# A change to a kernel

A Trainium2 kernel in raw Bass. Each change is traced through the code before it is run; then its result is given, and at the end why.

## The inputs

From the reference program:

~~~python
kernel_name = 'mk_gnn_resnorm_d4_gnn_r16_9bc49c'
~~~

The reference program's inputs, by name, type and shape:

~~~text
x: float32 [3125, 128]
src: int32 [50000]
dst: int32 [50000]
edge_attr_128: float32 [50000, 128]
edge_weight: float32 [50000]
L0_gnn_W1: float32 [128, 128]
L0_gnn_b1: float32 [128]
L0_gnn_W2: float32 [128, 128]
L0_gnn_b2: float32 [128]
L0_gnn_W3: float32 [128, 128]
L0_gnn_b3: float32 [128]
L1_gnn_weight_l: float32 [128, 128]
L1_gnn_weight_r: float32 [128, 128]
L1_gnn_att: float32 [1, 4, 32]
L1_gnn_bias: float32 [128]
L2_gnn_W_f: float32 [384, 128]
L2_gnn_b_f: float32 [128]
L2_gnn_W_s: float32 [384, 128]
L2_gnn_b_s: float32 [128]
L3_gnn_conv_W: float32 [10, 128, 128]
L3_gnn_conv_b: float32 [10, 128]
L3_gnn_ln_g: float32 [10, 128]
L3_gnn_ln_b: float32 [10, 128]
L3_gnn_res_W: float32 [128, 128]
L3_gnn_res_b: float32 [128]
L3_gnn_res_g: float32 [128]
L3_gnn_res_beta: float32 [128]
~~~

## The kernel

This version passes the check below. Parts that the changes do not touch are left out, as marked.

~~~python
import numpy as np
import concourse.bass as bass
from concourse import mybir
F32 = mybir.dt.float32
I32 = mybir.dt.int32
BF16 = mybir.dt.bfloat16
ALU = mybir.AluOpType
ACT = mybir.ActivationFunctionType
AX = mybir.AxisListType
N = 3125
E = 50000
D = 128
T = 125
NS = N // T
G = 6
NG = -(-N // G)
EB = 512
PARTS = 3
DJ = 25
ER = T
EC = E // ER
# ... lines 22 to 25 left out
class Order:
    def __init__(self, eng, sem):
        self.eng, self.sem, self.n, self.base = eng, sem, 0, 0
    def link(self, ins):
        ins.then_inc(self.sem, 1)
        self.n += 1
        self.eng.wait_ge(self.sem, self.base + self.n)
class Semaphores:
    def __init__(self, nc):
        self.nc, self.taken, self.c, self.stages = nc, [], {}, 0
    def take(self, name):
        self.taken.append(self.nc.alloc_semaphore(name))
        return self.taken[-1]
# ... lines 39 to 47 left out
def dram_scratch(nc):
    return {
        "edges": nc.dram_tensor("edge_list", [E + 128, 4], F32).ap(),
        "adj": nc.dram_tensor("adjacency", [NSP, 128, NS, BW], F32).ap(),
        "dinv": nc.dram_tensor("dinv_row", [N], F32).ap(),
        "h_r": nc.dram_tensor("gat_source_rows", [N, D], F32).ap(),
        "pair_dst": nc.dram_tensor("pair_dst_rows", [KP, 128], BF16).ap(),
        "breaks": nc.dram_tensor("segment_break_rows", [4, KP, 128], BF16).ap(),
        "p_src": nc.dram_tensor("gate_source_rows", [N, 2 * D], F32).ap(),
    }
def constants(nc, c):
    s_c = c["sems"].take("constants_step")
    with nc.Block() as block:
# ... lines 61 to 73 stand in the diff
            o.link(nc.gpsimd.affine_select(out=c["center_w"][:, :], in_=c["center_w"][:, :], compare_op=ALU.not_equal,
                                           fill=1.0 - 1.0 / D, base=0, pattern=[[-1, 128]], channel_multiplier=1))
GC = -(-NG // 128)
EL = 128 - G
NXQ = -(-NS // 4)
SUB = 3
BW = 450
GB = BW // G
NSP = -(-N // BW)
# ... lines 83 to 86 left out
UNITS = [[range(g, min(g + SUB, (b + 1) * GB - (NSP * GB - NG) * (ORDER[b] == NSP - 1)))
          for g in range(b * GB, (b + 1) * GB - (NSP * GB - NG) * (ORDER[b] == NSP - 1), SUB)] for b in range(NSP)]
def edge_lanes(nc, c, d, x_src, x_dst, x_w, x, columns):
    from contextlib import ExitStack
    with ExitStack() as ctx:
        def sb(name, shape, dt=F32):
# ... lines 93 to 107 stand in the diff
        group = sb("own_group_of_place", [128, GC])
        own = sb("own_group", [128, 2, GC])
        ind_i = sb("block_distance_i", [128, GC, NSP], I32)
        ind = sb("block_distance", [128, GC, NSP])
# ... lines 112 to 122 stand in the diff
        lanes = spare[:, 15 * EC:15 * EC + GC * 512].rearrange("p (k e w) -> p k e w", e=128, w=4)
        node_i = sb("self_member_i", [128, GC, G], I32)
        node = sb("self_node", [128, 2, GC, G])
        tile_i = sb("self_tile_i", [128, GC, G], I32)
# ... lines 127 to 135 stand in the diff
        left = sb("edges_left", [128, GC])
        left_over = sb("edges_left_over", [128, GC])
        extra = sb("extra_blocks", [128, GC])
        base = sb("extra_base", [128, GC])
# ... lines 140 to 147 left out
        (s_ld, s_ls, s_lw, s_pad, s_el, s_st, s_ask, s_thr, s_self, s_mask, s_wp, s_v, s_bl, s_cn, s_sr, s_sz, s_ex, s_sm, s_of, s_sh, s_bg,
         s_lt, s_tab, s_p, s_lx, s_xt, s_xc) = (c["sems"].take("lanes_" + n) for n in names)
        s_row = [c["sems"].take(f"search_row_gathered_{k}") for k in range(GC)]
        s_gl = [c["sems"].take(f"lanes_gathered_{k}") for k in range(GC)]
        s_fix = c["sems"].take("lanes_made_local")
        block = ctx.enter_context(nc.Block())
        @block.sync
        def _(sp):
            sp.dma_start(ei[:, 1, :], x_dst.rearrange("(p c) -> p c", p=ER)).then_inc(s_ld, 16)
# ... lines 157 to 174 left out
        def _(pool):
# ... lines 176 to 200 left out
            g.affine_select(out=c["group_steps"][:, k, :], in_=c["group_steps"][:, k, :], compare_op=ALU.not_equal, fill=1.0 - NSP * GB, base=-at, pattern=[[0, 128]],
                            channel_multiplier=1).then_inc(s_mask, 1)
# ... lines 203 to 247 left out
        def _(dve):
# ... lines 249 to 300 left out
            vec.scalar_tensor_tensor(v[:, :], base[:, :], -float(EL), start[:, :], ALU.mult, ALU.add).then_inc(s_of, 1)
            for k in range(GC):
                i = vec.tensor_scalar(begun[:, k, :], c["ramp"][:, 0:UO], base[:, k:k + 1], None, ALU.is_ge)
# ... lines 304 to 306 left out
            for k in range(GC):
                dve.wait_ge(s_gl[k], 16)
                vec.tensor_scalar(lanes[:, k, 0:EL, 1], lanes[:, k, 0:EL, 1], own[:, 1, k:k + 1], None, ALU.subtract).then_inc(s_fix, 1)
def build_adjacency(nc, c, d, stage):
    from contextlib import ExitStack
    with ExitStack() as ctx:
        def sb(name, shape, dt=F32):
            return ctx.enter_context(nc.sbuf_tensor(name, shape, dt))
# ... lines 315 to 322 stand in the diff
        xohr = sb("extra_source_onehot", [128, 128])
        xcell = sb("extra_weighted_cell", [128, CELLS])
        xsum = sb("extra_sum", [128, CELLS])
        steps = sb("extra_edge_ramp", [1, UO])
        e0r = sb("extra_first_edge_f", [1, UO])
        acc = ctx.enter_context(nc.psum_tensor("adjacency_sum", [128, BANKS, 512], F32))
# ... lines 329 to 332 left out
        (s_p, s_oh, s_mm, s_ev, s_om, s_oo, s_omm, s_oc, s_od, s_blk, s_loc, s_dg, s_xs, s_xp, s_xl, s_xv) = (c["sems"].take("build_" + n) for n in names)
        s_st = c["adj_stored"]
# ... lines 335 to 338 left out
        def bounds(eng, b):
            if b == 0:
                eng.wait_ge(s_xl, 1)
# ... lines 342 to 359 left out
                    g.tensor_scalar(xohr[:, 0:T], c["ramp"][:, 0:T], more[:, 0:1], None, ALU.is_equal)
                    wait_alone(pool, c, s_loc, i + 1)
                    g.tensor_scalar(xcell[:, :], c["ramp"][:, 0:CELLS], local[:, 0:1], more[:, 2:3], ALU.is_equal, ALU.mult).then_inc(s_oo, 1)
# ... lines 363 to 382 left out
                vec.tensor_tensor(ohr[:, k, 0:m, 0:T], c["ramp"][:, 0:T].unsqueeze(1).to_broadcast([128, m, T]),
                                  tab[:, 0, g0:g0 + m].unsqueeze(2).to_broadcast([128, m, T]), ALU.is_equal)
                for q, g in enumerate(u):
                    i = vec.tensor_scalar(cell[:, k, q, :], c["ramp"][:, 0:CELLS], tab[:, 1, g:g + 1], tab[:, 2, g:g + 1], ALU.is_equal, ALU.mult)
# ... lines 387 to 391 left out
                    vec.tensor_scalar(steps[:, :], c["ramp"][0:1, 0:UO], float(EL), float(EL), ALU.mult, ALU.add).then_inc(s_xv, 1)
# ... lines 393 to 464 left out
def degrees(nc, c, d, ly):
    from contextlib import ExitStack
    with ExitStack() as ctx:
        sb, pb = scope(nc, ctx)
# ... lines 469 to 475 left out
        s_d, s_v, s_a, s_in, s_n, s_t, s_c, s_st = (c["sems"].take("degree_" + n) for n in (
# ... lines 477 to 486 left out
        def _(act):
# ... lines 488 to 492 left out
            act.wait_ge(s_c, 1)
            act.dma_start(d["dinv"].rearrange("(s r) -> s r", r=T), c["dinv_rows"][:, :]).then_inc(s_st, 16)
            act.wait_ge(s_st, 16)
            act.dma_start(c["dinv_b"][:, :], d["dinv"].unsqueeze(0).to_broadcast([128, N])).then_inc(c["dinv_loaded"], 16)
# ... lines 497 to 508 left out
            o.link(vec.tensor_scalar(z[:, :], z[:, :], -0.5, 1.5, ALU.mult, ALU.add))
            o.link(vec.tensor_tensor(y[:, :], y[:, :], z[:, :], ALU.mult))
            vec.scalar_tensor_tensor(c["dinv_n"][:, :], deg[:, :], 0.0, y[:, :], ALU.is_gt, ALU.mult).then_inc(s_n, 1)
def shared_tensors(nc):
    def sb(name, shape, dt=F32):
# ... lines 514 to 520 stand in the diff
        "lane_passes": sb("pair_passes", [1, 2, KP]), "pair_tile": sb("pair_tile", [1, KP], I32), "pair_node": sb("pair_first_node_i", [1, KP], I32), "pair_edge": sb("pair_first_edge", [1, KP], I32),
        "dinv_n": sb("dinv_nodes", [T, NS]), "dinv_b": sb("dinv_all", [128, N]),
        "x_t": sb("x_t", [128, N]), "h_t": sb("h_t", [128, N]),
    }
# ... lines 525 to 532 left out
def scope(nc, stack):
    def sb(name, shape, dt=F32):
        return stack.enter_context(nc.sbuf_tensor(name, shape, dt))
    def pb(name, shape, dt=F32):
        return stack.enter_context(nc.psum_tensor(name, shape, dt))
    return sb, pb
NU = -(-E // 128)
UTL = -(-NU // 128)
# ... lines 541 to 543 left out
KP = NU + NS - 1
KP += -KP % 32
NPB = KP // PQ
KC = KP // 4
OUTSIDE = 4000
class EdgePath:
# ... lines 550 to 559 stand in the diff
        self.below = sb("units_below", [128, UTL, NS - 1])
        self.after = sb("pairs_up_to_tile", [NS - 1, 1])
        self.passed = sb("tile_passed", [NS - 1, KP])
        self.unit = sb("unit_of_pair", [128, KP])
        self.shift = sb("pair_first_node", [128, KP])
        self.work = sb("path_work", [128, 16 * 128])
        self.pick = self.work[:, 0:UTL * KP].rearrange("p (t k) -> p t k", t=UTL)
# ... lines 567 to 575 stand in the diff
                 "rows_copied", "rows_stored", "shifts_ready", "neighbours_found", "breaks_marked", "breaks_turned", "breaks_scaled", "breaks_along", "breaks_copied", "passes_turned")
        (self.s_ls, self.s_ld, self.s_pad, self.s_rm, self.s_p, self.s_v, self.s_bl, self.s_cn, self.s_ps, self.s_gr, self.s_pk, self.s_sf, self.s_pr,
         self.s_pd, self.s_dl, self.s_tr, self.s_tc, self.s_st, self.s_sh, self.s_nb, self.s_bm, self.s_bt, self.s_bs, self.s_ba, self.s_bc, self.s_pt) = (
            c["sems"].take("path_" + n) for n in names)
        self.o = None
    def loads(self, act):
        cut, mid = 128 * 128 * (UTL - 1), 128 * (E // 128)
        act.wait_ge(self.s_pad, 1)
        for row, x, sem in ((self.dst_i, self.x_dst, self.s_ld), (self.src_i, self.x_src, self.s_ls)):
            act.dma_start(row[:, 0:UTL - 1, :], x[0:cut].rearrange("(t p e) -> p t e", p=128, e=128)).then_inc(sem, 16)
            act.dma_start(row[0:FULL, UTL - 1, :], x[cut:mid].rearrange("(p e) -> p e", e=128)).then_inc(sem, 16)
            act.dma_start(row[FULL:FULL + 1, UTL - 1, 0:LAST], x[mid:E].unsqueeze(0)).then_inc(sem, 16)
    def stores(self, act, n):
        if n == 9:
            act.wait_ge(self.s_tc, 1)
            act.dma_start(self.d["pair_dst"].rearrange("(a k) e -> k a e", a=4), self.dstt[:, :, :]).then_inc(self.s_st, 16)
        if n == 11:
            act.wait_ge(self.s_bc, 1)
            act.dma_start(self.d["breaks"].rearrange("w (a k) e -> k w a e", a=4), self.broken[:, :, :, :]).then_inc(self.s_st, 16)
        if n == 13:
            act.wait_ge(self.s_st, 32)
# ... lines 597 to 614 left out
    def tensor(self, pe, n):
        nc, c, ps = self.nc, self.c, self.ps
        turned = ps[0:KC, 1:3, :].rearrange("k w (a e) -> k w a e", a=4)
        if n == 1:
            pe.wait_ge(self.s_bl, 1)
            for t in range(UTL):
                m = nc.tensor.matmul(ps[0:NS - 1, 0, 0:1], self.below[:, t, :], c["ones"][:, 0:1], start=t == 0, stop=t == UTL - 1)
            m.then_inc(self.s_cn, 1)
        if n == 3:
            pe.wait_ge(self.s_ps, 1)
            nc.tensor.matmul(ps[:, 1, 0:KP], c["ones"][0:NS - 1, :], self.passed[:, :], start=True, stop=True).then_inc(self.s_gr, 1)
        if n == 5:
            pe.wait_ge(self.s_pk, 1)
            for t in range(UTL):
                m = nc.tensor.matmul(ps[:, 2, 0:KP], self.dst_f[:, t, :], self.pick[:, t, :], start=t == 0, stop=t == UTL - 1)
            m.then_inc(self.s_pd, 1)
            pe.wait_ge(self.s_sf, 1)
            for t in range(UTL):
                m = nc.tensor.matmul(ps[:, 0, 0:KP], self.src_f[:, t, :], self.pick[:, t, :], start=t == 0, stop=t == UTL - 1)
            m.then_inc(self.s_pr, 1)
        if n == 7:
            pe.wait_ge(self.s_dl, 2)
            for a in range(4):
                m = nc.tensor.transpose(ps[0:KC, 1, a * 128:(a + 1) * 128], c["pair_dst"][:, a * KC:(a + 1) * KC], c["ident"][:, :])
            m.then_inc(self.s_tr, 1)
            pe.wait_ge(self.s_sh, 1)
            for w, k in enumerate((2, 0)):
                nc.tensor.matmul(ps[:, k, 0:KP], self.step[:, w, :], c["pair_dst"][:, :], start=True, stop=False)
                o, i = ((1, KP), (0, KP - 1)) if w == 0 else ((0, KP - 1), (1, KP))
                m = nc.tensor.matmul(ps[:, k, o[0]:o[1]], self.edge[:, w, :], c["pair_dst"][:, i[0]:i[1]], start=False, stop=True)
            m.then_inc(self.s_nb, 1)
        if n == 9:
            pe.wait_ge(self.s_tc, 1)
            pe.wait_ge(self.s_bm, 2)
            for w in range(2):
                for a in range(4):
                    m = nc.tensor.transpose(turned[:, w, a, :], self.differs[:, w, a * KC:(a + 1) * KC], c["ident"][:, :])
            m.then_inc(self.s_bt, 1)
        if n == 11:
            pe.wait_ge(self.s_bs, 1)
            pe.wait_ge(self.s_ba, 8)
            for w, e in ((0, 127), (1, 0)):
                for a in range(4):
                    m = nc.tensor.matmul(turned[0:1, w, a, 0:KC], self.breaks[:, 2 + w, a, e:e + 1], c["ident"][0:KC, 0:KC], start=True, stop=True)
            m.then_inc(self.s_pt, 1)
    def vector(self, dve, n):
        c, ps, vec, breaks = self.c, self.ps, self.nc.vector, self.breaks
# ... lines 662 to 673 left out
            vec.tensor_scalar(self.passed[:, :], c["ramp"][0:NS - 1, 0:KP], self.after[:, 0:1], None, ALU.is_ge).then_inc(self.s_ps, 1)
        if n == 4:
            dve.wait_ge(self.s_gr, 1)
            self.o.link(vec.tensor_tensor(self.unit[:, :], c["ramp"][:, 0:KP], ps[:, 1, 0:KP], ALU.subtract))
# ... lines 678 to 684 left out
        if n == 6:
# ... lines 686 to 688 left out
            vec.tensor_copy(c["pair_src"][:, :], ps[:, 0, 0:KP]).then_inc(self.s_dl, 1)
        if n == 8:
            dve.wait_ge(self.s_tr, 1)
            vec.tensor_copy(self.dstt[:, :, :].rearrange("k a e -> k (a e)"), ps[0:KC, 1, :]).then_inc(self.s_tc, 1)
            dve.wait_ge(self.s_nb, 1)
            for w, k in enumerate((2, 0)):
                vec.tensor_tensor(self.differs[:, w, :], ps[:, k, 0:KP], c["pair_dst"][:, :], ALU.not_equal).then_inc(self.s_bm, 1)
        if n == 10:
            dve.wait_ge(self.s_bt, 1)
            vec.tensor_scalar(breaks[:, 0:2, :, :].rearrange("k w a e -> k w (a e)"), ps[0:KC, 1:3, :], NEG, None, ALU.mult).then_inc(self.s_bs, 1)
# ... lines 699 to 703 left out
            vec.tensor_copy(self.broken[:, :, :, :], breaks[:, :, :, :]).then_inc(self.s_bc, 1)
        if n == 12:
            dve.wait_ge(self.s_pt, 1)
            vec.tensor_copy(c["lane_passes"][0:1, :, :].rearrange("o w (a k) -> o w a k", a=4), turned[0:1, :, :, 0:KC])
SPANS = [(k, min(BW, N - k)) for k in range(0, N, BW)]
READY = [[s for s in range(NS) if k < (s + 1) * T <= k + n] for k, n in SPANS]
# ... lines 710 to 715 stand in the diff
        self.tag, self.norm, self.weights, self.vectors = tag, norm, weights, vectors
        self.held = 0 if ring is None else HELD
        self.L = L = len(weights)
        self.nv = len(vectors)
        self.w = sb(tag + "_weights", [128, L, D])
        self.rows = sb(tag + "_vector_rows", [self.nv * L, D])
        self.ring = sb(tag + "_adjacency", [128, 2, NS, BW]) if ring is None else ring
        self.s_w = c["sems"].take(tag + "_weights_loaded")
        self.s_a = [c["sems"].take(f"{tag}_adjacency_loaded_{k}") for k in range(2)]
        self.loads = 16 * (L + sum(len(v) for v in vectors))
    def load(self, sp, d, n):
        sp.dma_start(self.ring[:, n % 2, :, :], d["adj"][n % NSP]).then_inc(self.s_a[n % 2], 16)
    def begin(self, eng, d):
        for l in range(self.L):
            eng.dma_start(self.w[:, l, :], self.weights[l]).then_inc(self.s_w, 16)
        for r, v in enumerate(self.vectors):
            for l in range(len(v)):
                eng.dma_start(self.rows[r * self.L + l:r * self.L + l + 1, :], v[l].unsqueeze(0)).then_inc(self.s_w, 16)
        for n in range(self.held, 2):
            self.load(eng, d, n)
class NormTail:
    def __init__(self, nc, c, ctx, tag, other, work=None):
        sb, _ = scope(nc, ctx)
        self.nc, self.c, self.other = nc, c, other
        work = sb(tag + "_work", [128, 3 * BW]) if work is None else work
        self.t = work[:, 0:2 * BW].rearrange("p (k c) -> p k c", k=2)
        self.sq = work[:, 2 * BW:3 * BW]
        self.eps = sb(tag + "_eps", [128, 1])
        (self.s_t, self.s_c, self.s_sq, self.s_vr, self.s_ln, self.s_dv, self.s_o, self.s_e) = (c["sems"].take(f"{tag}_{n}") for n in (
            "sum_ready", "centred", "squares_ready", "variance_ready", "log_ready", "deviation_ready", "out", "eps_ready"))
    def use(self, center, variance):
        self.center, self.variance = center, variance
    def tensor_center(self, pe, j):
        n = SPANS[j][1]
        pe.wait_ge(self.s_t, j + 1)
        if j >= 1:
            pe.wait_ge(self.s_o, j)
        self.nc.tensor.matmul(self.center[:, 0:n], self.c["center_w"][:, :], self.t[:, j % 2, 0:n], start=True, stop=True).then_inc(self.s_c, 1)
    def tensor_variance(self, pe, j):
        n = SPANS[j][1]
        pe.wait_ge(self.s_sq, j + 1)
        self.nc.tensor.matmul(self.variance[:, 0:n], self.c["mean_w"][:, :], self.sq[:, 0:n], start=True, stop=True).then_inc(self.s_vr, 1)
    def scalar(self, act, j):
        n = SPANS[j][1]
        sq = self.sq[:, 0:n]
        self.nc.scalar.preload_act_table_set(LOG_EXP)
        act.wait_ge(self.s_e, 1)
        act.wait_ge(self.s_c, j + 1)
        if j >= 1:
            act.wait_ge(self.s_o, j)
        self.nc.scalar.activation(sq, self.center[:, 0:n], ACT.Square).then_inc(self.s_sq, 1)
        act.wait_ge(self.s_vr, j + 1)
        self.nc.scalar.activation(sq, self.variance[:, 0:n], ACT.Ln, bias=self.eps[:, 0:1]).then_inc(self.s_ln, 1)
        act.wait_ge(self.s_ln, j + 1)
        self.nc.scalar.activation(sq, sq, ACT.Exp, scale=-0.5).then_inc(self.s_dv, 1)
    def vector(self, dve, j):
        c0, n = SPANS[j]
        if j == 0:
            self.nc.vector.memset(self.eps[:, :], EPS).then_inc(self.s_e, 1)
        self.nc.vector.tensor_tensor(self.t[:, j % 2, 0:n], self.other[:, c0:c0 + n], self.c["h_t"][:, c0:c0 + n], ALU.add).then_inc(self.s_t, 1)
        dve.wait_ge(self.s_dv, j + 1)
        self.nc.vector.tensor_tensor(self.c["x_t"][:, c0:c0 + n], self.center[:, 0:n], self.sq[:, 0:n], ALU.mult).then_inc(self.s_o, 1)
class NodesOut:
    def __init__(self, nc, c, ctx, norm, out):
        sb, _ = scope(nc, ctx)
        self.nc, self.c, self.norm, self.out = nc, c, norm, out
        self.rows = sb("out_nodes", [T, 2, WIDE, D])
        self.s_t, self.s_c = (c["sems"].take("out_" + n) for n in ("tiles_turned", "tiles_copied"))
        self.s_st = [c["sems"].take(f"out_stored_{k}") for k in range(2)]
    def use(self, turned):
        self.turned = turned
    def tensor(self, pe, j):
        pe.wait_ge(self.norm.s_o, j + 1)
        if j >= 1:
            pe.wait_ge(self.s_c, j)
        for k, s in enumerate(READY[j]):
            i = self.nc.tensor.transpose(self.turned[0:T, k * D:(k + 1) * D], self.c["x_t"][:, s * T:(s + 1) * T], self.c["ident"][:, :])
        i.then_inc(self.s_t, 1)
    def vector(self, dve, j):
        k = len(READY[j])
        dve.wait_ge(self.s_t, j + 1)
        if j >= 2:
            dve.wait_ge(self.s_st[j % 2], j // 2 * 16)
        self.nc.vector.tensor_copy(self.rows[:, j % 2, 0:k, :].rearrange("r s f -> r (s f)"), self.turned[0:T, 0:k * D]).then_inc(self.s_c, 1)
    def sync(self, sp):
        for j in range(NSP):
            s0, k = READY[j][0], len(READY[j])
            sp.wait_ge(self.s_c, j + 1)
# ... lines 804 to 809 stand in the diff
        sb, pb = scope(nc, ctx)
        self.nc, self.c, self.l = nc, c, l
        self.sum = sb("identity_branch", [128, N])
        self.sq = sb("identity_squares", [128, BW])
        self.normed = sb("identity_normed", [128, BW])
        self.ps = pb("identity_psum", [128, 512])
        (self.s_y, self.s_sq, self.s_vr, self.s_ln, self.s_dv, self.s_nm, self.s_o, self.s_x) = (c["sems"].take("identity_" + n) for n in (
            "multiplied", "squares_ready", "variance_ready", "log_ready", "deviation_ready", "normed", "out", "added"))
    def use(self, w, vecs, eps, variance, L, nv):
        self.w, self.eps, self.variance = w, eps, variance
        self.row = [vecs[:, r * L + self.l:r * L + self.l + 1] for r in range(nv)]
# ... lines 821 to 823 left out
    def tensor_multiply(self, pe, n):
        k = self.at(n)
        if k is not None:
            c0, cols = SPANS[k]
            if k >= 1:
                pe.wait_ge(self.s_nm, k)
            self.nc.tensor.matmul(self.ps[:, 0:cols], self.w[:, self.l, :], self.c["x_t"][:, c0:c0 + cols], start=True, stop=True).then_inc(self.s_y, 1)
    def tensor_variance(self, pe, n):
        k = self.at(n)
        if k is not None:
            cols = SPANS[k][1]
            pe.wait_ge(self.s_sq, k + 1)
            self.nc.tensor.matmul(self.variance[:, 0:cols], self.c["mean_w"][:, :], self.sq[:, 0:cols], start=True, stop=True).then_inc(self.s_vr, 1)
    def scalar_squares(self, act, n):
        k = self.at(n + 1)
        if k is not None:
            cols = SPANS[k][1]
# ... lines 841 to 852 left out
    def scalar_gelu(self, act, n):
        k = self.at(n)
        if k is not None:
            c0, cols = SPANS[k]
            act.wait_ge(self.s_nm, k + 1)
            self.nc.scalar.activation(self.sum[:, c0:c0 + cols], self.normed[:, 0:cols], ACT.Gelu, bias=self.row[2], scale=self.row[1]).then_inc(self.s_o, 1)
    def vector(self, dve, n):
        k = self.at(n)
        if k is not None:
            cols = SPANS[k][1]
            dve.wait_ge(self.s_dv, k + 1)
            if k >= 1:
                dve.wait_ge(self.s_o, k)
            self.nc.vector.scalar_tensor_tensor(self.normed[:, 0:cols], self.ps[:, 0:cols], self.row[0], self.sq[:, 0:cols], ALU.add, ALU.mult).then_inc(self.s_nm, 1)
    def pool(self, pool):
# ... lines 868 to 874 stand in the diff
    with ExitStack() as ctx:
# ... lines 876 to 882 stand in the diff
        op = pb(tag + "_out_psum", [128, 2, 512])
        vp = pb(tag + "_vector_psum", [128, 512])
        if norm:
            yb = sb(tag + "_normed", [128, CM])
# ... lines 887 to 891 left out
        (s_hm, s_hs, s_bs, s_br, s_cs, s_vt, s_bm, s_vec, s_sq, s_vr, s_dv, s_nm, s_ln, s_out, s_e) = (
            c["sems"].take(f"{tag}_{n}") for n in names)
        blocks = [(l, b, SPANS[b][0], SPANS[b][1]) for l in range(depth) for b in range(NSP)]
        ended = (depth - 1) * NSP
        if branch is not None:
            branch.use(w, vecs, eps, mp[:, 0, :], L, nv)
            tail.use(branch.ps, mp[:, 0, :])
# ... lines 899 to 913 stand in the diff
        def _(pool):
            if path is not None:
                path.pool(pool)
            if branch is not None:
                branch.pool(pool)
        @block.tensor
        def _(pe):
            pe.wait_ge(ly.s_w, ly.loads)
            nc.tensor.transpose(vp[:, 0:nv * L], ly.rows[:, :], c["ident"][0:nv * L, 0:nv * L]).then_inc(s_vt, 1)
# ... lines 923 to 936 left out
            def variance(n):
                cols = blocks[n][3]
                pe.wait_ge(s_sq, n + 1)
                nc.tensor.matmul(mp[:, 1, 0:cols], c["mean_w"][:, :], sq[:, 0:cols], start=True, stop=True).then_inc(s_vr, 1)
            multiply(0, 0)
            multiply(0, 1)
            for n, (l, b, _, cols) in enumerate(blocks):
                if n >= ly.held:
                    pe.wait_ge(ly.s_a[n % 2], ((n - ly.held) // 2 + 1) * 16)
                if n >= 2:
                    pe.wait_ge(s_br, n - 1)
                for s in range(NS):
                    if b == 0:
                        for k in range(NSP):
                            if s == READY[k][0]:
# ... lines 952 to 958 stand in the diff
                    if norm and n >= 1 and s == VAR_AT:
                        variance(n - 1)
                    if branch is not None and s == BRANCH_VAR_AT:
                        branch.tensor_variance(pe, n)
                    if n > ended and s == TAIL_AT[norm][0]:
# ... lines 964 to 969 stand in the diff
                        multiply(blocks[n - 1][0] + 1, blocks[n - 1][1])
                m.then_inc(s_bs, 1)
                if path is not None:
                    path.tensor(pe, n)
            if norm:
                variance(len(blocks) - 1)
            if nodes is not None:
# ... lines 977 to 982 stand in the diff
        def _(act):
            if path is not None:
                path.loads(act)
            act.wait_ge(s_vec, 1)
            act.wait_ge(s_e, 1)
            for n, (l, b, c0, cols) in enumerate(blocks):
                row = [vecs[:, r * L + l:r * L + l + 1] for r in range(nv)]
                yk = y[:, n % 2, 0:cols]
                if not norm:
                    act.wait_ge(s_br, n + 1)
                    nc.scalar.activation(c["h_t"][:, c0:c0 + cols], yk, ACT.Relu, bias=row[0]).then_inc(s_out, 1)
# ... lines 994 to 999 stand in the diff
                nc.scalar.activation(sq[:, 0:cols], yk, ACT.Square, bias=row[0]).then_inc(s_sq, 1)
                branch.scalar_squares(act, n)
                branch.scalar_deviation(act, n)
                act.wait_ge(s_vr, n + 1)
                nc.scalar.activation(sq[:, 0:cols], mp[:, 1, 0:cols], ACT.Ln, bias=eps[:, 0:1]).then_inc(s_ln, 1)
                act.wait_ge(s_ln, n + 1)
                nc.scalar.activation(sq[:, 0:cols], sq[:, 0:cols], ACT.Exp, scale=-0.5).then_inc(s_dv, 1)
                act.wait_ge(s_nm, n + 1)
                nc.scalar.activation(c["h_t"][:, c0:c0 + cols], yb[:, 0:cols], ACT.Gelu, bias=row[2], scale=row[1]).then_inc(s_out, 1)
# ... lines 1009 to 1012 left out
        def _(dve):
            vec = nc.vector
            vec.memset(eps[:, :], EPS).then_inc(s_e, 1)
            dve.wait_ge(ly.s_w, ly.loads)
            if norm:
                vec.tensor_reduce(wm[:, 0, :], w[:, :, :], AX.X, ALU.add).then_inc(s_cs, 1)
                dve.wait_ge(s_cs, 1)
                vec.tensor_scalar(wm[:, 1, :], wm[:, 0, :], 1.0 / D, None, ALU.mult).then_inc(s_cs, 1)
                dve.wait_ge(s_cs, 2)
                vec.tensor_tensor(w[:, :, :], w[:, :, :], wm[:, 1, :].unsqueeze(2).to_broadcast([128, L, D]), ALU.subtract).then_inc(s_cs, 1)
# ... lines 1023 to 1025 left out
                vec.tensor_tensor(vecs[:, 0:L], vecs[:, 0:L], mp[:, 0, 0:L], ALU.subtract).then_inc(s_vec, 1)
                dve.wait_ge(s_vec, 1)
            else:
                dve.wait_ge(s_vt, 1)
                vec.tensor_copy(vecs[:, :], vp[:, 0:nv * L]).then_inc(s_vec, 1)
            def scale(l, b):
# ... lines 1032 to 1038 stand in the diff
            if ly.held:
                dve.wait_ge(c["dinv_loaded"], 16)
            for n, (l, b, c0, cols) in enumerate(blocks):
                if n >= 1 and blocks[n - 1][0] + 1 < depth:
# ... lines 1043 to 1047 left out
                vec.tensor_tensor(yk, op[:, n % 2, 0:cols], c["dinv_b"][:, c0:c0 + cols], ALU.mult).then_inc(s_br, 1)
# ... lines 1049 to 1054 left out
                if norm:
                    dve.wait_ge(s_dv, n + 1)
                    if n >= 1:
                        dve.wait_ge(s_out, n)
                    vec.scalar_tensor_tensor(yb[:, 0:cols], yk, vecs[:, l:l + 1], sq[:, 0:cols], ALU.add, ALU.mult).then_inc(s_nm, 1)
                if n >= ended:
                    if n == ended and branch is not None:
# ... lines 1062 to 1067 stand in the diff
def add_and_norm(nc, c, tag, parts, meanwhile=None):
    from contextlib import ExitStack
    with ExitStack() as ctx:
        sb, pb = scope(nc, ctx)
# ... lines 1072 to 1075 left out
        s_v, s_v2, s_sum, s_mn, s_ct, s_sq, s_vr, s_dv, s_out, s_e = (c["sems"].take(f"{tag}_{n}") for n in (
# ... lines 1077 to 1096 left out
            nc.vector.tensor_tensor(c["x_t"][:, c0:c0 + n], t[:, c0:c0 + n], sq[:, b % 2, 0:n], ALU.mult).then_inc(s_out, 1)
# ... lines 1098 to 1121 left out
        def _(dve):
# ... lines 1123 to 1125 left out
            for b, (c0, n) in enumerate(COLS):
                cols = slice(c0, c0 + n)
# ... lines 1128 to 1132 left out
            for b, (c0, n) in enumerate(COLS):
                cols = slice(c0, c0 + n)
# ... lines 1135 to 1139 left out
def node_tables(nc, c, tag, tables, kept=None):
    from contextlib import ExitStack
    with ExitStack() as ctx:
        sb, pb = scope(nc, ctx)
# ... lines 1144 to 1154 left out
        ps = pb(tag + "_psum", [T, 2, per, width])
        s_w, s_v, s_n, s_b, s_mm, s_o, s_st, s_pt, s_rest = (c["sems"].take(f"{tag}_{n}") for n in (
# ... lines 1157 to 1213 left out
                    i = nc.tensor.matmul(ps[:, m % 2, s, :], c["x_t"][:, (s0 + s) * T:(s0 + s + 1) * T], w[:, t, :], start=True, stop=True)
# ... lines 1215 to 1222 left out
def attention(nc, c, d, att, rows, acc):
    from contextlib import ExitStack
    with ExitStack() as ctx:
        sb, pb = scope(nc, ctx)
        HW = HF + 1
        SW = HEADS * HW
        L = PQ * 128
# ... lines 1230 to 1271 left out
         s_fl, s_dp, s_c, s_cc, s_hf, s_tp, s_d, s_k, s_kk, s_sl, s_x, s_w, s_wc, s_msg, s_A, s_rs, s_O) = (c["sems"].take("att_" + n) for n in names)
        s_g = [c["sems"].take(f"att_sources_gathered_{k}") for k in range(HOLD)]
        s_dr = [c["sems"].take(f"att_node_rows_loaded_{k}") for k in range(4)]
        s_bk = [c["sems"].take(f"att_breaks_loaded_{k}") for k in range(3)]
# ... lines 1276 to 1317 left out
        def _(pe):
# ... lines 1319 to 1354 left out
            def weights(s):
# ... lines 1356 to 1564 left out
def attention_out(nc, c, acc, bias, out):
    from contextlib import ExitStack
    with ExitStack() as ctx:
        sb, pb = scope(nc, ctx)
# ... lines 1569 to 1574 left out
        s_ld, s_sm, s_sg, s_si, s_n, s_t, s_c = (c["sems"].take("att_out_" + n) for n in (
# ... lines 1576 to 1611 left out
def gated_conv(nc, c, d, ea, w_f, w_s, rows):
    from contextlib import ExitStack
    with ExitStack() as ctx:
        sb, pb = scope(nc, ctx)
# ... lines 1616 to 1634 left out
        (s_w, s_wn, s_cl, s_oh, s_oht, s_eT, s_et, s_z, s_zr, s_ab, s_ex, s_ln, s_sp, s_gt, s_msg, s_A, s_O) = (
            c["sems"].take("gate_" + n) for n in names)
        s_g = [c["sems"].take(f"gate_sources_gathered_{k}") for k in range(4)]
        s_e = [c["sems"].take(f"gate_edges_loaded_{k}") for k in range(4)]
        s_dr = [c["sems"].take(f"gate_node_rows_loaded_{k}") for k in range(4)]
# ... lines 1640 to 1739 left out
        def _(dve):
# ... lines 1741 to 1752 left out
                vec.tensor_tensor(oh[:, b % 4, :, :], c["ramp"][:, 0:T].unsqueeze(1).to_broadcast([128, PQ, T]),
                                  c["pair_dst"][:, b * PQ:(b + 1) * PQ].unsqueeze(2).to_broadcast([128, PQ, T]), ALU.is_equal).then_inc(s_oh, 1)
# ... lines 1755 to 1796 left out
            dve.wait_ge(s_O, KP)
            vec.tensor_tensor(c["h_t"][:, :], c["h_t"][:, :], odd[:, :], ALU.add)
def graph_network(nc, a, out):
    from contextlib import ExitStack
    c = shared_tensors(nc)
    c["sems"].begin(c)
    d = dram_scratch(nc)
# ... lines 1804 to 1809 stand in the diff
        c["dinv_rows"] = sb("dinv_rows", [NS, T])
        ly = Layers(nc, c, held, "gcn", [a[f"L0_gnn_W{i}"] for i in (1, 2, 3)], [[a[f"L0_gnn_b{i}"] for i in (1, 2, 3)]], False, columns)
        with ExitStack() as ctx:
            sb, _ = scope(nc, ctx)
# ... lines 1814 to 1819 left out
            c["extra_edge_step"] = sb("extra_edge_step", [128, GC])
            c["group_begun"] = sb("group_begun", [128, GC, UO])
            c["group_steps"] = sb("group_steps", [128, GC, 128])
            edge_lanes(nc, c, d, a["src"], a["dst"], a["edge_weight"], a["x"], columns)
# ... lines 1824 to 1837 stand in the diff
    with nc.sbuf_tensor("gate_target_rows", [T, PARTS, NS, 2 * D], BF16) as rows:
        node_tables(nc, c, "gate_tables", [([(wf[0:D, :], (0, D), True), (ws[0:D, :], (D, 2 * D), False)],
                                            [(a["L2_gnn_b_f"], (0, D), True), (a["L2_gnn_b_s"], (D, 2 * D), False)], None),
                                           ([(wf[D:2 * D, :], (0, D), True), (ws[D:2 * D, :], (D, 2 * D), False)], [], d["p_src"])], rows)
        gated_conv(nc, c, d, a["edge_attr_128"], wf, ws, rows)
    c["sems"].end()
    L = a["L3_gnn_conv_W"].shape[0]
    rows = {n: [a["L3_gnn_" + n][l] for l in range(L)] for n in ("conv_W", "conv_b", "ln_g", "ln_b")}
    with ExitStack() as ctx:
        ly = Layers(nc, c, ctx, "deep", rows["conv_W"] + [a["L3_gnn_res_W"]], [rows["conv_b"] + [a["L3_gnn_res_b"]], rows["ln_g"] + [a["L3_gnn_res_g"]],
                                                                              rows["ln_b"] + [a["L3_gnn_res_beta"]]], True)
        add_and_norm(nc, c, "norm2", [c["x_t"], c["x_t"], c["h_t"]], meanwhile=lambda sp: ly.begin(sp, d))
        branch = Residual(nc, c, ctx, L)
        tail = NormTail(nc, c, ctx, "norm3", branch.sum)
        gcn_layers(nc, c, d, ly, tail, branch=branch, nodes=NodesOut(nc, c, ctx, tail, out))
# ... lines 1853 to 1855 left out
def kernel(**inputs):
# ... lines 1857 to 1862 left out
    for name in _INS:
        a = _np.ascontiguousarray(inputs[name])
        if name == 'edge_attr_128':
            rows = _np.zeros((E + EB, D), a.dtype)
# ... lines 1867 to 1874 left out
~~~

## The check

Each version is built for the chip and then run in the instruction-level simulator with its race detector on. The run must end, and the outputs must be finite and agree with the reference within bounds. A version can fail by a data race, a semaphore race, a deadlock, NaN or inf, wrong values, a read of memory that it has not written, or a refusal by the build. The simulator fills memory that was never written with NaN and refuses most reads of bytes that still belong to an earlier tile.

## Change 1, to the kernel above

~~~diff
--- before.py
+++ after.py
@@ -61,13 +61,14 @@
         @block.gpsimd
         def _(pool):
             o = Order(pool, s_c)
-            nc.gpsimd.iota(c["ramp_i"][:, :], [[1, 640]], base=0, channel_multiplier=0)
+            ramp_i = c["h_t"][:, 0:640].bitcast(I32)
+            nc.gpsimd.iota(ramp_i, [[1, 640]], base=0, channel_multiplier=0)
             nc.gpsimd.iota(c["lane_i"][:, :], [[0, 1]], base=0, channel_multiplier=1)
             nc.gpsimd.memset(c["ones"][:, :], 1.0)
             nc.gpsimd.memset(c["ident"][:, :], 0.0)
             nc.gpsimd.memset(c["center_w"][:, :], -1.0 / D)
             o.link(nc.gpsimd.memset(c["mean_w"][:, :], 1.0 / D))
-            o.link(nc.gpsimd.tensor_copy(c["ramp"][:, :], c["ramp_i"][:, :]))
+            o.link(nc.gpsimd.tensor_copy(c["ramp"][:, :], ramp_i))
             o.link(nc.gpsimd.tensor_copy(c["lane"][:, :], c["lane_i"][:, :]))
             o.link(nc.gpsimd.affine_select(out=c["ident"][:, :], in_=c["ident"][:, :], compare_op=ALU.not_equal,
                                            fill=1.0, base=0, pattern=[[-1, 128]], channel_multiplier=1))
@@ -93,15 +94,17 @@
             return ctx.enter_context(nc.sbuf_tensor(name, shape, dt))
         def pb(name, shape, dt=F32):
             return ctx.enter_context(nc.psum_tensor(name, shape, dt))
-        ei = sb("edge_in", [ER, 2, EC], I32)
+        ei = c["h_t"][0:ER, 0:2 * EC].bitcast(I32).rearrange("p (k c) -> p k c", k=2)
+        found = c["h_t"][:, 2 * EC:(2 + GC) * EC].bitcast(I32).rearrange("p (k c) -> p k c", k=GC)
         spare = columns[:, 1, :, :].rearrange("p s c -> p (s c)")
         el = spare[0:ER, 0:4 * EC].rearrange("p (c w) -> p c w", w=4)
         ef, qf, rr, over = (spare[0:ER, k * EC:(k + 2) * EC].rearrange("p (k c) -> p k c", k=2) for k in (4, 6, 8, 10))
         wi, foundf, hits = spare[0:ER, 12 * EC:13 * EC], spare[:, 13 * EC:14 * EC], spare[:, 14 * EC:15 * EC]
         pad = sb("edge_pad", [128, 4])
-        qi = sb("edge_tile_i", [ER, 2, EC], I32)
-        thr_i = sb("group_threshold_i", [128, 128 * GC], I32)
-        thr = sb("group_threshold", [128, 128 * GC])
+        SPARE = 15 * EC + GC * 512
+        qi = spare[0:ER, SPARE:SPARE + 2 * EC].bitcast(I32).rearrange("p (k c) -> p k c", k=2)
+        thr_i = spare[:, SPARE + 2 * EC:SPARE + 2 * EC + 128 * GC].bitcast(I32)
+        thr, below = c["dinv_b"][:, 0:128 * GC], c["dinv_b"][0:ER, 128 * GC:256 * GC]
         own_i = sb("own_place_i", [128, GC], I32)
         place = sb("own_place", [128, GC])
         wraps = sb("own_place_wraps", [128, GC])
@@ -112,11 +115,9 @@
         inside = sb("group_in_blocks", [128, GC, NSP])
         final = sb("block_last_group", [128, GC])
         first = sb("row_first", [ER, 1])
-        below = sb("rows_below", [ER, 128 * GC])
         rowf = sb("search_row_f", [128, GC])
         rowi = sb("search_row_i", [128, GC], I32)
         xn = columns[0:T, 0, :, 0:D]
-        found = sb("search_rows", [128, GC, EC], I32)
         cnt = sb("below_in_row", [128, GC])
         start = sb("group_start", [128, GC])
         start_i = sb("group_start_i", [128, GC], I32)
@@ -127,9 +128,8 @@
         tile = sb("self_tile", [128, GC, G])
         srow = sb("self_row", [128, GC, G])
         sover = sb("self_row_over", [128, GC, G])
-        nxt = sb("next_group", [128, 2, 128])
-        prv = sb("previous_group", [128, 2, 128])
-        earlier = sb("earlier_groups", [128, 128])
+        nxt, prv = (c["dinv_b"][:, (256 + 32 * k) * 8:(288 + 32 * k) * 8].rearrange("p (k e) -> p k e", k=2) for k in range(2))
+        earlier = c["dinv_b"][:, 2560:2688]
         size = sb("group_size", [128, GC])
         more_i = sb("more_blocks_i", [128, GC], I32)
         more = sb("more_blocks", [128, GC])
@@ -315,8 +315,8 @@
         CELLS, RING, BANKS, EXTRA_AT = NS * G, 6, 6, 2
         SPREAD_AT, PLACED_AT, FIRST_AT, LISTED_AT = 6, 13, 14, 21
         tab = c["lane_words"]
-        ohr = sb("source_onehot", [128, RING, SUB, 128])
-        cell = sb("weighted_cell", [128, RING, SUB, CELLS])
+        ohr = c["dinv_b"][:, 0:RING * SUB * 128].rearrange("p (k q r) -> p k q r", k=RING, q=SUB)
+        cell = c["h_t"][:, 0:RING * SUB * CELLS].rearrange("p (k q i) -> p k q i", k=RING, q=SUB)
         more = sb("extra_words", [128, 4])
         local = sb("extra_cell", [128, 1])
         first_cell = sb("extra_first_cell", [128, 1])
@@ -514,7 +514,7 @@
         return nc.alloc_sbuf_tensor(name, shape, dt)
     return {
         "sems": Semaphores(nc),
-        "ramp_i": sb("ramp_i", [128, 640], I32), "ramp": sb("ramp", [128, 640]),
+        "ramp": sb("ramp", [128, 640]),
         "lane_i": sb("lane_i", [128, 1], I32), "lane": sb("lane", [128, 1]),
         "ones": sb("ones", [128, 128]), "ident": sb("ident", [128, 128]), "mean_w": sb("mean_w", [128, 128]), "center_w": sb("center_w", [128, 128]),
         "pair_src": sb("pair_src", [128, KP], I32), "pair_dst": sb("pair_dst_local", [128, KP]),
@@ -550,10 +550,9 @@
     def __init__(self, nc, c, d, ctx, x_src, x_dst):
         sb, pb = scope(nc, ctx)
         self.nc, self.c, self.d, self.x_src, self.x_dst = nc, c, d, x_src, x_dst
-        self.src_i = sb("unit_src_i", [128, UTL, 128], I32)
-        self.dst_i = sb("unit_dst_i", [128, UTL, 128], I32)
-        self.src_f = sb("unit_src", [128, UTL, 128])
-        self.dst_f = sb("unit_dst", [128, UTL, 128])
+        whole = sb("unit_nodes_i", [128, 2, UTL, 128], I32)
+        self.floats = sb("unit_nodes", [128, 2, UTL, 128])
+        self.src_i, self.dst_i, self.src_f, self.dst_f = whole[:, 0, :, :], whole[:, 1, :, :], self.floats[:, 0, :, :], self.floats[:, 1, :, :]
         self.lanes = sb("unit_of_lane", [128, UTL])
         self.ends_i = sb("tile_ends_i", [128, NS - 1], I32)
         self.ends = sb("tile_ends", [128, NS - 1])
@@ -567,9 +566,9 @@
         self.dstt = sb("pair_dst_turned", [KC, 4, 128], BF16)
         self.step = sb("next_lane", [128, 2, 128])
         self.edge = sb("far_lane", [128, 2, 128])
-        self.differs = sb("neighbour_differs", [128, 2, KP])
+        self.differs = whole.ap().rearrange("p k t e -> p (k t e)")[:, 0:2 * KP].bitcast(F32).rearrange("p (k e) -> p k e", k=2)
         self.breaks = self.work[0:KC, :].rearrange("p (w a e) -> p w a e", w=4, a=4)
-        self.broken = sb("breaks_stored", [KC, 4, 4, 128], BF16)
+        self.broken = self.floats.ap().rearrange("p k t e -> p (k t e)")[0:KC, :].bitcast(BF16).rearrange("k (w a e) -> k w a e", w=4, a=4)
         self.ps = pb("path_psum", [128, 3, 512])
         names = ("src_loaded", "dst_loaded", "pads_written", "ramps_ready", "pool_step", "vector_step", "units_compared", "units_counted", "tiles_passed",
                  "pairs_tiled", "picks_ready", "src_ready", "src_picked", "dst_picked", "local_ready", "rows_turned",
@@ -710,6 +709,7 @@
 WIDE = max(len(r) for r in READY)
 VAR_AT, MUL_AT, BRANCH_AT, BRANCH_VAR_AT, NODES_AT = 8, 17, 2, 13, 4
 TAIL_AT = {False: (4, 8), True: (19, 23)}
+TABLES_AT = 19
 class Layers:
     def __init__(self, nc, c, ctx, tag, weights, vectors, norm, ring=None):
         sb, _ = scope(nc, ctx)
@@ -804,6 +804,64 @@
             sp.dma_start(self.out[s0 * T:(s0 + k) * T, :].rearrange("(s r) f -> r s f", r=T), self.rows[:, j % 2, 0:k, :]).then_inc(self.s_st[j % 2], 16)
         for k in range(2):
             sp.wait_ge(self.s_st[k], 16 * len(range(k, NSP, 2)))
+class TablesTail:
+    def __init__(self, nc, c, d, ctx, norm, weights, rows, path):
+        sb, _ = scope(nc, ctx)
+        self.nc, self.c, self.norm, self.weights, self.rows, self.table = nc, c, norm, weights, rows, d["h_r"]
+        self.w = sb("gat_weights", [128, 2 * D])
+        self.rest = path.work[0:T, 3 * BW:3 * BW + WIDE * D].rearrange("r (t f) -> r t f", t=WIDE)
+        self.out = path.floats[0:T, :, :, :]
+        self.room = rows.ap().rearrange("r p s f -> r (p s f)")[:, 0:2 * NS * D].bitcast(F32).rearrange("r (s f) -> r s f", s=NS)
+        self.s_w, self.s_m, self.s_p, self.s_r, self.s_c = (c["sems"].take("gat_" + n) for n in (
+            "weights_loaded", "tiles_multiplied", "parts_ready", "rest_ready", "sources_copied"))
+        self.s_st = [c["sems"].take(f"gat_sources_stored_{k}") for k in range(2)]
+    def use(self, ps):
+        self.ps = ps[0:T, :, :, :].rearrange("r a t f -> r a (t f)")
+        self.both = self.ps.rearrange("r a (b w) -> r a b w", b=2)
+    def halves(self, j, a):
+        return [(k, 2 * k, min(2 * k + 2, len(READY[j])), self.both[:, k, 0:min(2, len(READY[j]) - 2 * k), a * D:(a + 1) * D]) for k in range(2)]
+    def load(self, eng):
+        for k, w in enumerate(self.weights):
+            eng.dma_start(self.w[:, k * D:(k + 1) * D], w).then_inc(self.s_w, 16)
+    def tensor(self, pe, j):
+        if j == 0:
+            pe.wait_ge(self.s_w, 32)
+        else:
+            pe.wait_ge(self.s_r, 2 * j - 1)
+        pe.wait_ge(self.norm.s_o, j + 1)
+        for k, s in enumerate(READY[j]):
+            i = self.nc.tensor.matmul(self.ps[:, k // 2, (k % 2) * 2 * D:(k % 2 + 1) * 2 * D], self.c["x_t"][:, s * T:(s + 1) * T], self.w[:, :], start=True, stop=True)
+        i.then_inc(self.s_m, 1)
+    def scalar(self, act, j):
+        s0, n = READY[j][0], len(READY[j])
+        act.wait_ge(self.s_m, j + 1)
+        for _, a, b, ps in self.halves(j, 0):
+            i = self.nc.scalar.copy(self.rows[:, 0, s0 + a:s0 + b, :], ps)
+        i.then_inc(self.s_p, 1)
+        for p in (1, 2):
+            act.wait_ge(self.s_r, 2 * j + p)
+            self.nc.scalar.copy(self.rows[:, p, s0:s0 + n, :], self.rest[:, 0:n, :]).then_inc(self.s_p, 1)
+    def vector(self, dve, j):
+        s0, n = READY[j][0], len(READY[j])
+        dve.wait_ge(self.s_m, j + 1)
+        if j >= 2:
+            dve.wait_ge(self.s_st[j % 2], j // 2 * 16)
+        for _, a, b, ps in self.halves(j, 1):
+            i = self.nc.vector.tensor_copy(self.out[:, j % 2, a:b, :], ps)
+        i.then_inc(self.s_c, 1)
+        dve.wait_ge(self.s_p, 3 * j + 1)
+        for _, a, b, ps in self.halves(j, 0):
+            i = self.nc.vector.tensor_tensor(self.rest[:, a:b, :], ps, self.rows[:, 0, s0 + a:s0 + b, :], ALU.subtract)
+        i.then_inc(self.s_r, 1)
+        dve.wait_ge(self.s_p, 3 * j + 2)
+        self.nc.vector.tensor_tensor(self.rest[:, 0:n, :], self.rest[:, 0:n, :], self.rows[:, 1, s0:s0 + n, :], ALU.subtract).then_inc(self.s_r, 1)
+    def store(self, sp, j):
+        s0, n = READY[j][0], len(READY[j])
+        sp.wait_ge(self.s_c, j + 1)
+        sp.dma_start(self.table[s0 * T:(s0 + n) * T, :].rearrange("(s r) f -> r s f", r=T), self.out[:, j % 2, 0:n, :]).then_inc(self.s_st[j % 2], 16)
+    def stored(self, sp):
+        for k in range(2):
+            sp.wait_ge(self.s_st[k], 16 * len(range(k, NSP, 2)))
 class Residual:
     FROM, EVERY = 8, 3
     def __init__(self, nc, c, ctx, l):
@@ -868,7 +926,7 @@
         for k, (c0, cols) in enumerate(SPANS):
             pool.wait_ge(self.s_o, k + 1)
             self.nc.gpsimd.tensor_tensor(self.sum[:, c0:c0 + cols], self.sum[:, c0:c0 + cols], self.c["x_t"][:, c0:c0 + cols], ALU.add).then_inc(self.s_x, 1)
-def gcn_layers(nc, c, d, ly, tail, path=None, branch=None, nodes=None):
+def gcn_layers(nc, c, d, ly, tail, path=None, branch=None, nodes=None, tables=None):
     from contextlib import ExitStack
     L, tag, norm, w, ring, nv = ly.L, ly.tag, ly.norm, ly.w, ly.ring, ly.nv
     depth = L if branch is None else L - 1
@@ -876,7 +934,7 @@
         sb, pb = scope(nc, ctx)
         CM = BW
         vecs = sb(tag + "_vectors", [128, nv * L])
-        h = sb(tag + "_scaled_nodes", [T, 2, NS, D])
+        h = [sb(tag + "_scaled_nodes", [T, NS, D]), sb(tag + "_scaled_nodes_odd", [T, NS, D]) if tables is None else tables.room]
         y = sb(tag + "_aggregate", [128, 2, CM])
         eps = sb(tag + "_eps", [128, 1])
         hp = pb(tag + "_node_psum", [128, 2, WIDE, D])
@@ -899,15 +957,24 @@
             nodes.use(vp)
         else:
             tail.use(path.ps[:, 0, :], path.ps[:, 1, :])
+            tables.use(hp)
         block = ctx.enter_context(nc.Block())
         @block.sync
         def _(sp):
+            if tables is not None:
+                tables.load(sp)
             if ly.held:
                 for k in range(2):
                     sp.wait_ge(c["adj_stored"][k], 16 * len(range(1 - k, NSP, 2)))
             for n in range(2, len(blocks)):
                 sp.wait_ge(s_bs, n - 1)
                 ly.load(sp, d, n)
+                if tables is not None and n >= ended + 4:
+                    tables.store(sp, n - ended - 4)
+            if tables is not None:
+                for j in range(len(blocks) - ended - 4, NSP):
+                    tables.store(sp, j)
+                tables.stored(sp)
             if nodes is not None:
                 nodes.sync(sp)
         @block.gpsimd
@@ -952,7 +1019,7 @@
                                 pe.wait_ge(s_hs, l * NSP + k + 1)
                                 if l == 0 and k + 2 < NSP:
                                     multiply(0, k + 2)
-                    m = nc.tensor.matmul(op[:, n % 2, 0:cols], h[:, l % 2, s, :], ring[0:T, n % 2, s, 0:cols],
+                    m = nc.tensor.matmul(op[:, n % 2, 0:cols], h[l % 2][:, s, :], ring[0:T, n % 2, s, 0:cols],
                                          start=s == 0, stop=s == NS - 1)
                     if branch is not None and s == BRANCH_AT:
                         branch.tensor_multiply(pe, n)
@@ -964,6 +1031,8 @@
                         tail.tensor_center(pe, n - ended - 1)
                     if n > ended and s == TAIL_AT[norm][1]:
                         tail.tensor_variance(pe, n - ended - 1)
+                    if tables is not None and n > ended and s == TABLES_AT:
+                        tables.tensor(pe, n - ended - 1)
                     if nodes is not None and n > ended + 1 and s == NODES_AT:
                         nodes.tensor(pe, n - ended - 2)
                     if n >= 1 and s == MUL_AT and blocks[n - 1][0] + 1 < depth:
@@ -977,6 +1046,8 @@
                 nodes.tensor(pe, NSP - 2)
             tail.tensor_center(pe, NSP - 1)
             tail.tensor_variance(pe, NSP - 1)
+            if tables is not None:
+                tables.tensor(pe, NSP - 1)
             if nodes is not None:
                 nodes.tensor(pe, NSP - 1)
         @block.scalar
@@ -994,6 +1065,7 @@
                     path.stores(act, n)
                     if n >= ended:
                         tail.scalar(act, n - ended)
+                        tables.scalar(act, n - ended)
                     continue
                 nc.scalar.preload_act_table_set(LOG_EXP)
                 act.wait_ge(s_br, n + 1)
@@ -1032,7 +1104,7 @@
                 m = l * NSP + b
                 s0, k = READY[b][0], len(READY[b])
                 dve.wait_ge(s_hm, m + 1)
-                vec.tensor_tensor(h[:, l % 2, s0:s0 + k, :], hp[0:T, m % 2, 0:k, :],
+                vec.tensor_tensor(h[l % 2][:, s0:s0 + k, :], hp[0:T, m % 2, 0:k, :],
                                   c["dinv_n"][:, s0:s0 + k].unsqueeze(2).to_broadcast([T, k, D]), ALU.mult).then_inc(s_hs, 1)
             for b in range(NSP):
                 scale(0, b)
@@ -1062,6 +1134,8 @@
                         dve.wait_ge(branch.s_x, NSP)
                     dve.wait_ge(s_out, n + 1)
                     tail.vector(dve, n - ended)
+                    if tables is not None:
+                        tables.vector(dve, n - ended)
             if nodes is not None:
                 for j in (NSP - 2, NSP - 1):
                     nodes.vector(dve, j)
@@ -1804,6 +1878,8 @@
     constants(nc, c)
     c["adj_stored"] = [c["sems"].take(f"adjacency_columns_stored_{k}") for k in range(2)]
     c["dinv_loaded"] = c["sems"].take("dinv_loaded")
+    target = ExitStack()
+    rows = target.enter_context(nc.sbuf_tensor("gat_target_rows", [T, PARTS, NS, D], BF16))
     with ExitStack() as held:
         sb, _ = scope(nc, held)
         columns = sb("adjacency_columns", [128, 2, NS, BW])
@@ -1824,14 +1900,13 @@
             build_adjacency(nc, c, d, columns)
             degrees(nc, c, d, ly)
         path = EdgePath(nc, c, d, held, a["src"], a["dst"])
-        gcn_layers(nc, c, d, ly, NormTail(nc, c, held, "norm0", c["x_t"], path.work), path=path)
+        norm = NormTail(nc, c, held, "norm0", c["x_t"], path.work)
+        gcn_layers(nc, c, d, ly, norm, path=path, tables=TablesTail(nc, c, d, held, norm, (a["L1_gnn_weight_l"], a["L1_gnn_weight_r"]), rows, path))
     c["sems"].end()
     with nc.sbuf_tensor("attention_sums", [T, 2, NS, HEADS * (HF + 1)], F32) as acc:
-        with nc.sbuf_tensor("gat_target_rows", [T, PARTS, NS, D], BF16) as rows:
-            node_tables(nc, c, "gat_tables", [([(a["L1_gnn_weight_l"], (0, D), False)], [], None),
-                                              ([(a["L1_gnn_weight_r"], (0, D), False)], [], d["h_r"])], rows)
-            attention(nc, c, d, a["L1_gnn_att"], rows, acc)
+        attention(nc, c, d, a["L1_gnn_att"], rows, acc)
         attention_out(nc, c, acc, a["L1_gnn_bias"], c["h_t"])
+    target.close()
     add_and_norm(nc, c, "norm1", [c["x_t"], c["h_t"]])
     c["sems"].end()
     wf, ws = a["L2_gnn_W_f"], a["L2_gnn_W_s"]
~~~

### Trace

1. Diff, in order.
   - `constants`: the int ramp moves to `h_t[:, 0:640]`.
   - `edge_lanes`: `ei` and `found` move to `h_t`; `qi` and `thr_i` to `spare`; `thr`, `below`, `nxt`, `prv`, `earlier` to `dinv_b`.
   - `build_adjacency`: `ohr` moves to `dinv_b`, `cell` to `h_t`.
   - `shared_tensors`: `ramp_i` goes.
   - `EdgePath`: `src_i`/`dst_i` become `whole`, `src_f`/`dst_f` become `floats`; `differs` aliases `whole`, `broken` aliases `floats`.
   - `TABLES_AT = 19` and class `TablesTail`: semaphores `s_w, s_m, s_p, s_r, s_c, s_st[2]`.
   - `gcn_layers`: `h` becomes a list whose odd entry is `tables.room`; PSUM `hp` is shared with the tables; new calls on sync, PE, ACT, DVE.
   - `graph_network`: `rows` is allocated before `held` and closed after `attention_out`; the first `node_tables` call goes.

2. Extents of the early aliases. EC = 400, NG = 521, GC = 5. `ei` covers columns 0:800 of `h_t`, `found` 800:2800, both inside 3125. `spare` has 25·450 = 11250 columns; SPARE = 6000+2560 = 8560, `qi` ends at 9360, `thr_i` at 10000, clear of `lanes` (6000:8560). In `dinv_b`: `thr` 0:640, `below` 640:1280, `nxt` 2048:2304, `prv` 2304:2560, `earlier` 2560:2688. Disjoint.

3. `ohr` takes 6·3·128 = 2304 columns of `dinv_b`; `cell` takes 6·3·150 = 2700 of `h_t`. The previous users sit in `edge_lanes`, a separate Block. The next writer of `dinv_b` is the `act.dma_start(c["dinv_b"]...)` in `degrees`; the next printed writer of `h_t` is the Relu in `gcn_layers`. Some lines of those stages are left out, but nothing printed shows an overlap in time.

4. `EdgePath`. NU = 391, UTL = 4, KP = 416, KC = 104. `differs` needs 832 of 1024 words; `broken` needs 2048 bf16 and has 1024 words, an exact fit. `differs` is written at n = 8 after `dve.wait_ge(self.s_nb, 1)`; PE raises that at n = 7, after its n = 5 waits `s_pk` and `s_sf` for the float forms. `broken` is written at n = 10, after `s_bt` from PE at n = 9, so behind the n = 5 matmuls that read `floats`. The page on TensorE in the Trainium skill has matmuls start and end in program order, which makes that chain hold.

5. Is `floats` free when `TablesTail.out` writes it? `broken` is read by the DMA issued on ACT at n = 11; ACT passes `act.wait_ge(self.s_st, 32)` at n = 13. The first `out` write is DVE j = 0 at n = 14, after `norm.s_dv`, which ACT raises later than n = 13. Ordered. `rest` is `work[0:125, 1350:1862]`, inside 2048; the last use of `breaks` is PE n = 11, long before.

6. READY counts: 3, 4, 3, 4, 4, 3, 4, total 25; WIDE = 4. `out` is [125, 2, 4, 128], so four tiles fit. `room` is 6400 bf16 viewed as 3200 fp32 = 25·128. It holds layer 1 (n = 7..13). ACT first writes `rows` after `s_m >= 1`, raised by a PE matmul at n = 15, s = 19, behind every layer-1 read. Layer 2 uses `h[0]`. No overlap.

7. `hp` reuse against the layers. The last `multiply(2, 6)` is at n = 14, s = 17; at s = 21 PE waits `s_hs >= 21`, so DVE has read it. The tables start at n = 15, and for n >= 15 `blocks[n - 1][0] + 1 < depth` is 3 < 3, false. Tile k goes to bank k//2, columns (k%2)·256; `both` gives [bank, tile, 256], and `halves` cuts a·128. Lengths 3 and 4 give halves of 2+1 and 2+2. Source and read agree.

8. Semaphore values. j = 0: `s_m` = 1; ACT `s_p` = 1; DVE waits 1, `s_r` = 1; ACT waits 1, `s_p` = 2; DVE waits 2, `s_r` = 2; ACT waits 2, `s_p` = 3. j = 1: PE waits `s_r >= 1`, raised after the last PSUM reads of j = 0. Next, DVE waits `s_p >= 4`, so ACT's read of `rest` at `s_p` = 3 is over. j = 6: PE waits 11, the first `s_r` increment of j = 5; ACT waits 13 and 14. Each in-place subtract waits for `s_p >= 3j+2`. The part splitting is arithmetically right.

9. Deadlock? PE at n = 15, s = 19 needs `norm.s_o >= 1`; tail centre and variance ran at s = 4 and 8, so DVE iteration 14 reaches `s_o`, then waits `s_m`. Sync: store 0 at n = 18 needs `s_bs >= 17` and `s_c >= 1`. DVE j = 2 waits `s_st[0] >= 16`; PE n = 16 completes from DVE iteration 15 alone. DVE j = 3 waits store 1, at sync n = 19, with `s_bs >= 18`; PE n = 17 needs `s_o >= 3` and `s_r >= 3`, both already given. DVE j = 4 needs store 2 at n = 20, `s_bs >= 19`; PE n = 18 needs `s_o >= 4`, `s_r >= 5`, given by iterations 17 and 16. Stores 3 to 6 follow the loop, then `stored` waits 64 and 48. It all drains. Two weight DMAs give `s_w` = 32.

10. Do ACT and DVE share a PSUM bank at once? ACT: `act.wait_ge(self.s_m, j + 1)`, then copies of `halves(j, 0)`: banks 0 and 1, columns 0:128 and 256:384, partitions 0:125. DVE: `dve.wait_ge(self.s_m, j + 1)`, then `tensor_copy` of `halves(j, 1)`: banks 0 and 1, columns 128:256 and 384:512, same partitions. Both are released by the same increment, and both read bank 0 first. The `s_p >= 3j+1` wait stands only before DVE's second pair of reads; the first pair has no edge to ACT in either direction. For j < 2 not even the store wait separates them. The PSUM page of the Trainium skill counts two engines on one bank and quadrant as a collision, reads against reads and disjoint columns included. The columns are disjoint and nothing is written, so values stay right unless the checker models the bank; whether it applies the rule to two reads is not stated. The other printed shared banks are ordered: `center` is read by ACT Square, then by DVE after `s_dv`.

11. Space. The `gcn_layers` stage gains 19200 (rows) + 1024 (weights) and loses 12800 + 3328 + 4096 + 2560 bytes. The build stage loses 9216 + 10800 + 2560 against 19200. `edge_lanes` loses more than 19200. The first two stages shrink, and so does the third. LIFO order `rows`, `held`, `acc` holds at `target.close()`.

12. Weighing. Aliases, counts, drain order and arithmetic close. The open place is step 10: with no order between ACT's and DVE's first reads of `hp` after `s_m`, a bank conflict is forecast at j = 0. If only accesses with a write count as conflicts, the version would pass.

Verdict before the run: it fails with a data race (chance of passing: 50 in 100).

### Result

The version failed with a data race.

~~~text
PsumBankConflict: PSUM bank conflict (core 0): Activation READ(gcn_node_psum) and the earlier DVE READ(gcn_node_psum) both use PSUM bank 3, partitions 0-31, and nothing orders them: the earlier instruction is DVE instruction #858 and engine Activation is only synchronized with DVE instructions through #857.
Prior Instruction I-5354 : DVE TensorCopy wait:S[gat_tiles_multiplied]>=1 out=[dt.float32@unit_nodes_set:[[1024, 125], [1, 256]]] in=[dt.float32@gcn_node_psum_set+128:[[1024, 125], [256, 2], [1, 128]]] 
Current Instruction I-5094 : ACT TensorCopy wait:S[gat_tiles_multiplied]>=1 out=[dt.bfloat16@gat_target_rows_set:[[9600, 125], [1, 256]]] in=[dt.float32@gcn_node_psum_set:[[1024, 125], [256, 2], [1, 128]]] 
~~~

## Trying a fix

Step 10 found this fault. At j = 0, `gat_tiles_multiplied` >= 1 frees both: DVE I-5354, instruction #858, reads `halves(0, 1)`, and Activation I-5094, synchronized only through #857, reads `halves(0, 0)`, both in PSUM bank 3. ACT needs a wait on `s_c`, which follows DVE's first reads.

~~~diff
--- before.py
+++ after.py
@@ -836,4 +836,5 @@
         s0, n = READY[j][0], len(READY[j])
         act.wait_ge(self.s_m, j + 1)
+        act.wait_ge(self.s_c, j + 1)
         for _, a, b, ps in self.halves(j, 0):
             i = self.nc.scalar.copy(self.rows[:, 0, s0 + a:s0 + b, :], ps)
~~~

Each round now orders DVE's copies, `s_c`, ACT's copies, `s_p`, then DVE's subtracts, so both banks change hands in both directions. `s_c` rises once per j and before DVE waits for `s_p`, so no cycle arises; for j >= 2 it hangs on a store that PE and sync reach without ACT's round j. The next PE write already waits for the first `s_r`. What remains is a later fault, in attention for instance, hidden until now. Chance of passing: 86 in 100.

The patched version passed the check.

The run confirms that ordering ACT's first copies after `s_c` removes the conflict and that no second fault follows in the check; the patched version was not run on a chip.

The patch cures the fault and keeps the whole change. It gives up the overlap of the two first copies, and for j >= 2 holds ACT's behind DVE's `s_st` wait too. Moving DVE's source copies to just after `dve.wait_ge(self.s_p, 3 * j + 1)` and before the first subtracts would also order them (not run).

## Why change 1 failed

The rule that decides the case is in the PSUM page of the Trainium skill: two engines that access one bank and quadrant at the same time collide, reads against reads at disjoint columns included. By that page a chip is harmed too whenever the reads overlap in time: `PSUM_COLLISION` and mostly wrong data (not run).

In the printed lines before the change, DVE alone read `hp`, in the scaling after `s_hm`. The change gave it a second reader, ACT.

The trace in hindsight. The forecast was right. Step 10 decided it: the shared increment, the two column ranges in one bank, and the late `s_p` wait hold.

One phrase in step 10 is false: "so values stay right unless the checker models the bank". By the PSUM page colliding reads mostly return wrong data, whichever columns they take. The remark there on `j < 2` also suggests that the store wait separates the two engines from j = 2 on; it does not, since it orders DVE only after an earlier store and has no edge to ACT's copies of round j.

The tile counts of step 6, the `s_r` and `s_p` values of step 8 and the final store waits of step 9 hold on a recount. The doubt in steps 10 and 12, whether two reads count as a conflict, is settled by the message. Step 3 rested partly on left-out lines; the patched version, which keeps those aliases, supports it in the simulator only.

To carry over. When one semaphore increment releases two engines onto a matmul result, map each engine's slice to its PSUM bank and quadrant, and where the slices share one, require an ordering edge even if both only read disjoint columns.
